# A change to a kernel

A Trainium2 kernel in raw Bass. Each change is traced through the code before it is run; then its result is given, and at the end why.

## The inputs

From the reference program:

~~~python
kernel_name = 'mk_rec_standalone_d1_rec_r8_ed65d7'
~~~

The reference program's inputs, by name, type and shape:

~~~text
r_user_id: int32 [2048]
r_target_tag: int32 [2048]
r_target_artist: int32 [2048]
r_hist_tags: int32 [2048, 200]
r_hist_artists: int32 [2048, 200]
r_seq_lengths: int32 [2048]
L0_rec_hist_weights: float32 [512, 200]
L0_rec_user_table: float32 [12500, 64]
L0_rec_tag_table: float32 [12500, 64]
L0_rec_artist_table: float32 [12500, 64]
L0_rec_att_w0: float32 [80, 256]
L0_rec_att_b0: float32 [80]
L0_rec_att_a0: float32 [1]
L0_rec_att_w1: float32 [40, 80]
L0_rec_att_b1: float32 [40]
L0_rec_att_a1: float32 [1]
L0_rec_att_w2: float32 [1, 40]
L0_rec_att_b2: float32 [1]
L0_rec_mlp_w0: float32 [128, 256]
L0_rec_mlp_b0: float32 [128]
L0_rec_mlp_a0: float32 [1]
L0_rec_mlp_w1: float32 [64, 128]
L0_rec_mlp_b1: float32 [64]
L0_rec_mlp_a1: float32 [1]
L0_rec_mlp_w2: float32 [1, 64]
L0_rec_mlp_b2: float32 [1]
~~~

## The kernel

This version passes the check below. Parts that the changes do not touch are left out, as marked.

~~~python
from contextlib import ExitStack
import concourse.bass as bass
from concourse import mybir
F32 = mybir.dt.float32
I32 = mybir.dt.int32
U32 = mybir.dt.uint32
ALU = mybir.AluOpType
ACT = mybir.ActivationFunctionType
AX_X = mybir.AxisListType.X
P = 128
CHUNK = 4
SLOTS = 2
PASS = CHUNK * SLOTS
MASKED = -1000000000.0
HUGE = 3.0e38
META = 8
def program(nc, lengths, rows, user_table, tag_table, artist_table, a_w0, a_b0, a_a0, a_w1, a_b1, a_a1,
            a_w2, a_b2, m_w0, m_b0, m_a0, m_w1, m_b1, m_a1, m_w2, m_b2, keys_dram, sorted_rows, out):
    B, ROW = rows.shape
    T = ROW - META
    N, E = tag_table.shape
    GROUPS = B // P
    H0, H1 = a_w0.shape[1], a_w1.shape[1]
    M0, M1 = m_w0.shape[1], m_w1.shape[1]
    T //= 2
    PASSES = T // PASS
    COLS = CHUNK * P
    X0, X1 = H0 + 1, H1 + 1
    HALF_P = P // 2
    PAIRS = COLS // 2
    W = E + 1
    assert user_table.shape[0] == N and artist_table.shape[0] == N
    assert 2 * E == P and T % PASS == 0 and X0 <= P and X1 <= HALF_P and CHUNK == 4
    with ExitStack() as ctx:
        def sb(name, shape, dt=F32):
            return ctx.enter_context(nc.sbuf_tensor(name, shape, dt))
        def ps(name, shape):
            return ctx.enter_context(nc.psum_tensor(name, shape, F32))
        def sem(name):
            return ctx.enter_context(nc.semaphore(name))
        def sems(name):
            return [sem(f"{name}{k}") for k in range(SLOTS)]
# ... lines 43 to 50 left out
        signs = sb("signs", [P, B])
        sign_sum = sb("sign_sum", [P, GROUPS])
        rank_f = sb("rank_f", [P, GROUPS])
        rank = sb("rank", [P, GROUPS], U32)
        row_sb = sb("row_sb", [P, GROUPS, ROW], I32)
        wrap = sb("wrap", [P, GROUPS, ROW], I32)
        perm = sb("perm", [P, GROUPS], I32)
# ... lines 58 to 72 stand in the diff
        w_q = sb("w_q", [E + 1, X0])
        w_diff_lo = sb("w_diff_lo", [E, H0])
        w_1 = sb("w_1", [X0, HALF_P])
        w_2 = sb("w_2", [P, 2])
        slopes = sb("slopes", [P, 4])
        coslopes = sb("coslopes", [P, 4])
        mw_0 = sb("mw_0", [P, 2, M0])
        mb_0 = sb("mb_0", [M0, 1])
        mw_1 = sb("mw_1", [M0, M1])
        mb_1 = sb("mb_1", [M1, 1])
        mw_2 = sb("mw_2", [M1 + 1, 1])
        head_idx = sb("head_idx", [P, META], I32)
        head = sb("head", [P, 3, E])
        q_cur = sb("q_cur", [P, E])
# ... lines 87 to 93 stand in the diff
        keys_t = [sb(f"keys_t{k}", [P, COLS]) for k in range(SLOTS)]
        neg_0 = [sb(f"neg_0{k}", [X0, COLS]) for k in range(SLOTS)]
        hid_0 = [sb(f"hid_0{k}", [X0, COLS]) for k in range(SLOTS)]
        neg_1 = [sb(f"neg_1{k}", [P, PAIRS]) for k in range(SLOTS)]
        hid_1 = [sb(f"hid_1{k}", [P, PAIRS]) for k in range(SLOTS)]
        place = [sb(f"place{k}", [P, CHUNK]) for k in range(SLOTS)]
        open_ = [sb(f"open{k}", [P, CHUNK]) for k in range(SLOTS)]
        score = [sb(f"score{k}", [P, CHUNK + 1]) for k in range(SLOTS)]
# ... lines 102 to 121 stand in the diff
        s_key = sem("s_key")
        s_own_keys = sem("s_own_keys")
        s_key_out = sem("s_key_out")
        s_key_row = sem("s_key_row")
        s_walk_sum = sem("s_walk_sum")
        s_users_in = sem("s_users_in")
        s_beats = sem("s_beats")
        s_signs = sem("s_signs")
        s_rank = sem("s_rank")
        s_wrap = sem("s_wrap")
        s_clamped = sem("s_clamped")
# ... lines 133 to 138 stand in the diff
        s_wprep = sem("s_wprep")
# ... lines 140 to 146 stand in the diff
        s_q_t = sem("s_q_t")
        s_state = sem("s_state")
        s_left = sem("s_left")
        s_inv = sem("s_inv")
        s_group = sem("s_group")
        s_stage = sems("s_stage")
        s_got = sems("s_got")
        s_summed = sems("s_summed")
# ... lines 155 to 171 left out
        s_feat_t = sem("s_feat_t")
        s_feat_sb = sem("s_feat_sb")
        s_m0 = sem("s_m0")
        s_mx0 = sem("s_mx0")
        s_mneg0 = sem("s_mneg0")
        s_mhid0 = sem("s_mhid0")
        s_m1 = sem("s_m1")
        s_mx1 = sem("s_mx1")
# ... lines 180 to 189 stand in the diff
        def passes(eng, g):
# ... lines 191 to 240 stand in the diff
        def _(pool):
            pool.iota(tie_own[:, :], [[-1, GROUPS]], base=B - 1, channel_multiplier=-GROUPS,
                      allow_small_or_imprecise_dtypes=True).then_inc(s_const, 1)
            pool.iota(pass_start[:, :], [[PASS, PASSES]], base=0, channel_multiplier=0,
                      allow_small_or_imprecise_dtypes=True).then_inc(s_const, 1)
            pool.iota(group_start[:, :], [[P, GROUPS]], base=0, channel_multiplier=0,
                      allow_small_or_imprecise_dtypes=True).then_inc(s_const, 1)
            for k in range(SLOTS):
                pool.iota(place[k][:, :], [[1, CHUNK]], base=CHUNK * k, channel_multiplier=0,
                          allow_small_or_imprecise_dtypes=True).then_inc(s_const, 1)
            pool.memset(ident[:, :], 0.0).then_inc(s_const, 1)
# ... lines 252 to 257 stand in the diff
                pool.indirect_dma_start(
# ... lines 259 to 268 stand in the diff
                pool.wait_ge(s_head_idx, head_loads)
                for n, (table, col) in enumerate(((user_table, 1), (tag_table, 2), (artist_table, 3))):
                    pool.indirect_dma_start(
# ... lines 272 to 299 stand in the diff
            act.wait_ge(s_ones, 1)
            loads = [
                (w_keys[0:E, 0:H0], a_w0[3 * E:4 * E, :]), (w_keys[E:P, 0:H0], a_w0[E:2 * E, :]),
                (w_diff_hi[E:P, :], a_w0[2 * E:3 * E, :]), (w_diff_lo[:, :], a_w0[2 * E:3 * E, :]),
                (w_q[0:E, 0:H0], a_w0[0:E, :]), (w_q[E:E + 1, 0:H0], a_b0),
                (w_1[0:H0, 0:H1], a_w1), (w_1[H0:X0, 0:H1], a_b1), (w_1[H0:X0, H1:X1], ones[0:1, 0:1]),
# ... lines 306 to 322 left out
            for n, (j0, j1, lo, hi) in enumerate(CLAMPS):
                act.wait_ge(s_wrap, 2 * n + 2)
                act.activation(row_sb[:, j0:j1, lo:hi], row_sb[:, j0:j1, lo:hi], ACT.Relu).then_inc(s_clamped, 1)
            def turn(k, i):
                act.wait_ge(s_turned[k], i + 1)
                act.activation(keys_t[k][:, :], p_t[k][:, :], ACT.Copy).then_inc(s_keys_t[k], 1)
            def relu0(k, i):
                act.wait_ge(s_l0[k], i + 1)
                act.activation(neg_0[k][:, :], p_0[k][0:X0, :], ACT.Relu, scale=-1.0).then_inc(s_neg0[k], 1)
            def relu1(k, i):
                act.wait_ge(s_l1[k], i + 1)
                act.activation(neg_1[k][:, :], p_1[k][:, 0:PAIRS], ACT.Relu, scale=-1.0).then_inc(s_neg1[k], 1)
            def exp(k, i):
                act.wait_ge(s_below[k], i + 1)
                act.activation(prob[k][:, :], below[k][:, :], ACT.Exp).then_inc(s_prob[k], 1)
            def step(k, i, before):
                relu1(*before)
# ... lines 340 to 345 stand in the diff
                act.wait_ge(s_q_turned, g + 1)
                act.activation(q_t[0:E, :], p_q[0:E, 0:P], ACT.Copy).then_inc(s_q_t, 1)
                turn(0, first)
# ... lines 349 to 355 stand in the diff
            act.wait_ge(s_planned, 1)
            group(0, 0, first_end(act), None)
            with act.Fori(1, GROUPS) as g:
                first, end = passes(act, g)
                group(g, first, end, (1, first - 1))
# ... lines 361 to 387 stand in the diff
            def turn(k, i):
                pe.wait_ge(s_keys[k], i + 1)
                for t in range(CHUNK):
                    mm = pe.transpose(p_t[k][:, t * P:(t + 1) * P], keys[k][:, t, 0:P], ident[:, :])
                mm.then_inc(s_turned[k], 1)
            def target(k):
                pe.matmul(p_0[k][0:X0, :], w_q[:, :], q_t[:, :].unsqueeze(1).broadcast_to([E + 1, CHUNK, P]),
                          start=True, stop=False)
            def layer0(k, i):
                pe.wait_ge(s_keys_t[k], i + 1)
                pe.matmul(p_0[k][0:X0, :], w_keys[:, :], keys_t[k][:, :],
                          start=False, stop=True).then_inc(s_l0[k], 1)
            def layer1(k, i):
                by_parity = hid_0[k][:, :].rearrange("h (t s b) -> h s t b", s=2, b=P)
                pe.wait_ge(s_hid0[k], i + 1)
                for s in range(2):
                    mm = pe.matmul(p_1[k][s * HALF_P:(s + 1) * HALF_P, 0:PAIRS], w_1[:, :], by_parity[:, s],
                                   start=True, stop=True)
                mm.then_inc(s_l1[k], 1)
            def layer2(k, i):
                pe.wait_ge(s_hid1[k], i + 1)
                for t in range(0, CHUNK, 2):
                    c = k * CHUNK + t
                    mm = pe.matmul(p_s[:, c:c + 2], hid_1[k][:, t * P // 2:(t + 2) * P // 2], w_2[:, :],
                                   start=True, stop=True)
                mm.then_inc(s_l2[k], 1)
            def step(k, i, before):
                target(k)
                turn(k, i)
# ... lines 417 to 422 stand in the diff
                pe.transpose(p_q[0:E, 0:P], q_cur[:, :], ident[:, :]).then_inc(s_q_turned, 1)
                turn(0, first)
                pe.wait_ge(s_q_t, g + 1)
                target(0)
                layer0(0, first)
# ... lines 428 to 434 stand in the diff
            pe.wait_ge(s_planned, 1)
            group(0, 0, first_end(pe), None)
            with pe.Fori(1, GROUPS) as g:
                first, end = passes(pe, g)
# ... lines 439 to 472 stand in the diff
                ins = dve.memset(tile[:, :], 0.0)
# ... lines 474 to 480 stand in the diff
            dve.memset(ones[:, :], 1.0)
            dve.memset(zeros16[:, :], 0.0).then_inc(s_ones, 1)
            dve.wait_ge(s_len, 16)
            dve.wait_ge(s_const, 3)
            dve.tensor_scalar(full_own[:, :], len_own[:, :], 0.0, float(T), ALU.is_le, ALU.mult).then_inc(s_key, 1)
            dve.tensor_scalar(walk_own[:, :], len_own[:, :], 0.0, float(T), ALU.max, ALU.min).then_inc(s_key, 1)
            dve.wait_ge(s_key, 2)
            dve.tensor_tensor(walk_own[:, :], full_own[:, :], walk_own[:, :], ALU.add).then_inc(s_key, 1)
# ... lines 489 to 492 left out
            dve.tensor_scalar(neg_key[:, :], key_own[:, :], -1.0, None, ALU.mult).then_inc(s_own_keys, 1)
            dve.tensor_tensor(walks[:, :, :], walk_own[:, :].unsqueeze(1).broadcast_to([P, PASSES, GROUPS]),
                              pass_start[:, :].unsqueeze(2).broadcast_to([P, PASSES, GROUPS]), ALU.is_gt) \
                .then_inc(s_plan, 1)
            dve.wait_ge(s_plan, 1)
# ... lines 498 to 507 stand in the diff
            dve.wait_ge(s_plan, 4)
# ... lines 509 to 517 stand in the diff
                if j:
                    dve.wait_ge(s_beats, j)
                dve.tensor_scalar(beats[:, :], key_row[:, :], key_own[:, j:j + 1], 0.0, ALU.is_gt, ALU.add,
                                  accum_out=rank_f[:, j:j + 1]).then_inc(s_beats, 1)
            dve.wait_ge(s_rows, 16)
            for n, (j0, j1, lo, hi) in enumerate(CLAMPS):
                x, y = row_sb[:, j0:j1, lo:hi], wrap[:, j0:j1, lo:hi]
                dve.tensor_scalar(y, x, 0.0, float(N), ALU.is_lt, ALU.mult).then_inc(s_wrap, 1)
                dve.wait_ge(s_wrap, 2 * n + 1)
                dve.scalar_tensor_tensor(x, x, float(N - 1), y, ALU.min, ALU.add).then_inc(s_wrap, 1)
            dve.wait_ge(s_signs, GROUPS - HALF)
            dve.tensor_scalar(rank_f[:, HALF:GROUPS], sign_sum[:, HALF:GROUPS], float(B - 1), 0.5,
                              ALU.add, ALU.mult).then_inc(s_beats, 1)
# ... lines 531 to 533 left out
            dve.tensor_tensor(w_keys[E:P, 0:H0], w_keys[E:P, 0:H0], w_diff_hi[E:P, :], ALU.subtract).then_inc(s_wprep, 1)
            dve.tensor_tensor(w_q[0:E, 0:H0], w_q[0:E, 0:H0], w_diff_lo[:, :], ALU.add).then_inc(s_wprep, 1)
# ... lines 536 to 544 stand in the diff
                dve.tensor_tensor(rows_[:, :, 0:E], rows_[:, :, E:P],
                                  q_cur[:, :].unsqueeze(1).broadcast_to([P, CHUNK, E]), ALU.mult) \
                    .then_inc(s_keys[k], 1)
            def prelu(hid, neg, x, coslope, done):
                dve.scalar_tensor_tensor(hid, neg, coslope, x, ALU.mult, ALU.add).then_inc(done, 1)
            def prelu0(k, i):
                dve.wait_ge(s_neg0[k], i + 1)
                prelu(hid_0[k][:, :], neg_0[k][:, :], p_0[k][0:X0, :], coslopes[0:X0, 0:1], s_hid0[k])
            def prelu1(k, i):
                dve.wait_ge(s_neg1[k], i + 1)
                prelu(hid_1[k][:, :], neg_1[k][:, :], p_1[k][:, 0:PAIRS], coslopes[:, 1:2], s_hid1[k])
            def scores(k, i):
                o = 1 - k
                dve.tensor_scalar(open_[k][:, :], place[k][:, :], left[:, 0:1], HUGE, ALU.is_lt, ALU.mult) \
                    .then_inc(s_open[k], 1)
                dve.wait_ge(s_l2[k], i + 1)
                dve.wait_ge(s_open[k], i + 1)
                dve.scalar_tensor_tensor(score[k][:, 0:CHUNK], open_[k][:, :], MASKED,
# ... lines 563 to 569 stand in the diff
                dve.wait_ge(s_max[k], i + 1)
                dve.tensor_scalar(below[k][:, :], score[k][:, :], score[o][:, CHUNK:CHUNK + 1], None,
                                  ALU.subtract).then_inc(s_below[k], 1)
            def weigh(k, i):
                o = 1 - k
                dve.wait_ge(s_prob[k], i + 1)
                dve.wait_ge(s_sum[o], i + 1)
                if k == SLOTS - 1:
                    dve.wait_ge(s_left, i + 1)
                dve.tensor_tensor(part[k][:, :, :], keys[k][:, :, E:P + 1],
                                  prob[k][:, :].unsqueeze(2).broadcast_to([P, CHUNK + 1, W]), ALU.mult) \
                    .then_inc(s_part[k], 1)
                dve.wait_ge(s_part[k], i + 1)
                dve.tensor_reduce(keys[o][:, CHUNK, E:P + 1], part[k][:, :, :].rearrange("p t e -> p e t"),
                                  AX_X, ALU.add).then_inc(s_sum[k], 1)
            def step(k, i, before):
                fill(k, i)
                prelu1(*before)
# ... lines 588 to 606 stand in the diff
                if before:
                    scores(*before)
# ... lines 609 to 627 stand in the diff
            end = dve.value_load(first_pass[0:1, GROUPS:GROUPS + 1], min_val=2, max_val=GROUPS * PASSES)
            prelu1(1, end - 1)
# ... lines 630 to 646 stand in the diff
    from concourse.bass_utils import run_bass_kernel_spmd as run
    x = {name: np.asarray(a) for name, a in inputs.items()}
    tags, artists = x["r_hist_tags"], x["r_hist_artists"]
    B, T = tags.shape
    hist = np.stack([tags.reshape(B, T // CHUNK, CHUNK), artists.reshape(B, T // CHUNK, CHUNK)], axis=2)
    own = np.stack([x["r_seq_lengths"], x["r_user_id"], x["r_target_tag"], x["r_target_artist"],
                    np.arange(B, dtype=np.int32)] + [np.zeros(B, np.int32)] * (META - 5), axis=1)
# ... lines 654 to 672 left out
    sorted_rows = nc.dram_tensor("sorted_rows", arrays["rows"].shape, I32, kind="Internal").ap()
# ... lines 674 to 677 left out
    return run(nc, [arrays], core_ids=[0]).results[0]["out"].reshape(B)
~~~

## The check

Each version is built for the chip and then run in the instruction-level simulator with its race detector on. The run must end, and the outputs must be finite and agree with the reference within bounds. A version can fail by a data race, a semaphore race, a deadlock, NaN or inf, wrong values, a read of memory that it has not written, or a refusal by the build. The simulator fills memory that was never written with NaN and refuses most reads of bytes that still belong to an earlier tile.

## Change 1, to the kernel above

~~~diff
--- before.py
+++ after.py
@@ -58,15 +58,23 @@
         pass_start = sb("pass_start", [P, PASSES])
         walks = sb("walks", [P, PASSES, GROUPS])
         walk_sum = sb("walk_sum", [P, PASSES])
-        ones = sb("ones", [P, 1])
-        group_start = sb("group_start", [1, GROUPS])
-        users_in = sb("users_in", [1, PASSES])
-        pass_used = sb("pass_used", [1, GROUPS, PASSES])
-        n_pass = sb("n_pass", [1, GROUPS])
+        ones = sb("ones", [P, P])
+        group_start = sb("group_start", [P, GROUPS])
+        users_in = sb("users_in", [P, PASSES])
+        pass_used = sb("pass_used", [P, GROUPS, PASSES])
+        n_pass = sb("n_pass", [P, GROUPS])
         zeros16 = sb("zeros16", [1, GROUPS])
         spare = sb("spare", [1, 8])
         pass_end = sb("pass_end", [1, GROUPS])
         first_pass = sb("first_pass", [1, GROUPS + 1], I32)
+        before_last = sb("before_last", [P, GROUPS])
+        top_len = sb("top_len", [1, GROUPS], I32)
+        top_full = sb("top_full", [1, GROUPS])
+        top_walk = sb("top_walk", [1, GROUPS])
+        rest = sb("rest", [1, GROUPS])
+        slot_rest = sb("slot_rest", [1, SLOTS, GROUPS])
+        rest_number = sb("rest_number", [1, GROUPS], I32)
+        rest_landed = sb("rest_landed", [1, SLOTS, GROUPS], I32)
         ident = sb("ident", [P, P])
         w_keys = sb("w_keys", [P, X0])
         w_diff_hi = sb("w_diff_hi", [P, H0])
@@ -87,7 +95,7 @@
         q_t = sb("q_t", [E + 1, P])
         left = sb("left", [P, 1])
         inv_sum = sb("inv_sum", [P, 1])
-        feat = sb("feat", [P, GROUPS, 4 * E])
+        feat = sb("feat", [P, 4 * E])
         stage = [sb(f"stage{k}", [P, 2 * CHUNK], I32) for k in range(SLOTS)]
         got = [sb(f"got{k}", [P, 2, CHUNK, E]) for k in range(SLOTS)]
         keys = [sb(f"keys{k}", [P, CHUNK + 1, P + 1]) for k in range(SLOTS)]
@@ -102,20 +110,25 @@
         below = [sb(f"below{k}", [P, CHUNK + 1]) for k in range(SLOTS)]
         prob = [sb(f"prob{k}", [P, CHUNK + 1]) for k in range(SLOTS)]
         part = [sb(f"part{k}", [P, CHUNK + 1, W]) for k in range(SLOTS)]
-        feat_t = [sb(f"feat_t{k}", [P, 2, COLS]) for k in range(2)]
-        mx_0 = [sb(f"mx_0{k}", [M0, COLS]) for k in range(2)]
-        mneg_0 = [sb(f"mneg_0{k}", [M0, COLS]) for k in range(2)]
-        mhid_0 = [sb(f"mhid_0{k}", [M0, COLS]) for k in range(2)]
-        mx_1 = [sb(f"mx_1{k}", [M1, COLS]) for k in range(2)]
-        mneg_1 = [sb(f"mneg_1{k}", [M1, COLS]) for k in range(2)]
-        mhid_1 = [sb(f"mhid_1{k}", [M1 + 1, COLS]) for k in range(2)]
-        result = sb("result", [P, GROUPS])
+        feat_t = sb("feat_t", [P, 2, P])
+        mx_0 = sb("mx_0", [M0, P])
+        mneg_0 = sb("mneg_0", [M0, P])
+        mhid_0 = sb("mhid_0", [M0, P])
+        mx_1 = sb("mx_1", [M1, P])
+        mneg_1 = sb("mneg_1", [M1, P])
+        mhid_1 = sb("mhid_1", [M1 + 1, P])
+        exp_z = sb("exp_z", [P, 1])
+        result = sb("result", [P, 1])
+        result_user = sb("result_user", [P, 1], I32)
         p_t = [ps(f"p_t{k}", [P, COLS]) for k in range(SLOTS)]
         p_0 = [ps(f"p_0{k}", [P, COLS]) for k in range(SLOTS)]
         p_1 = [ps(f"p_1{k}", [P, COLS]) for k in range(SLOTS)]
         p_s = ps("p_s", [P, COLS])
         p_q = ps("p_q", [P, COLS])
-        p_m = [p_s, p_q, *p_t]
+        pm_t = p_q[:, P:3 * P]
+        pm_0 = p_q[0:M0, 3 * P:4 * P]
+        pm_1 = p_q[0:M1, P:2 * P]
+        pm_2 = p_q[:, 2 * P:2 * P + 1]
         s_len = sem("s_len")
         s_rows = sem("s_rows")
         s_const = sem("s_const")
@@ -133,6 +146,9 @@
         s_scattered = sem("s_scattered")
         s_plan = sem("s_plan")
         s_planned = sem("s_planned")
+        s_top_len = sem("s_top_len")
+        s_top = sem("s_top")
+        s_rest = sem("s_rest")
         s_perm = sem("s_perm")
         s_zeroed = sem("s_zeroed")
         s_weights = sem("s_weights")
@@ -140,7 +156,7 @@
         s_ones = sem("s_ones")
         s_head_idx = sem("s_head_idx")
         s_head = sem("s_head")
-        s_taken = sem("s_taken")
+        s_left_set = sem("s_left_set")
         s_head_used = sem("s_head_used")
         s_q_cur = sem("s_q_cur")
         s_q_turned = sem("s_q_turned")
@@ -180,10 +196,11 @@
         s_mneg1 = sem("s_mneg1")
         s_mhid1 = sem("s_mhid1")
         s_m2 = sem("s_m2")
+        s_exp_z = sem("s_exp_z")
+        s_denom = sem("s_denom")
         s_result = sem("s_result")
         s_out = sem("s_out")
-        BATCHES = B // COLS
-        assert BATCHES == len(p_m)
+        LANDED = 16 * 2 * CHUNK
         HALF = GROUPS // 2
         CLAMPS = [(0, GROUPS, 2 * T + 1, 2 * T + 4), (0, HALF, 0, 2 * T), (HALF, GROUPS, 0, 2 * T)]
         block = ctx.enter_context(nc.Block())
@@ -191,50 +208,63 @@
             a = eng.value_load(first_pass[0:1, bass.ds(g, 1)], min_val=0, max_val=GROUPS * PASSES)
             b = eng.value_load(first_pass[0:1, bass.ds(g + 1, 1)], min_val=0, max_val=GROUPS * PASSES)
             return a, b
+        def last_pass_landed(eng, g, k):
+            return eng.value_load(rest_landed[0:1, k, bass.ds(g, 1)], min_val=0, max_val=LANDED)
         def first_end(eng):
             return eng.value_load(first_pass[0:1, 1:2], min_val=2, max_val=PASSES)
         @block.sync
         def _(sp):
             sp.dma_start(len_own[:, :], lengths.rearrange("(p j) -> p j", p=P)).then_inc(s_len, 16)
-            sp.dma_start(row_sb[:, :, :], rows.rearrange("(p j) c -> p j c", p=P)).then_inc(s_rows, 16)
             sp.wait_ge(s_own_keys, 1)
             sp.dma_start(keys_dram.rearrange("(p j) -> p j", p=P), key_own[:, :]).then_inc(s_key_out, 16)
             sp.wait_ge(s_key_out, 16)
             sp.dma_start(key_row[:, :], keys_dram.partition_broadcast(P)).then_inc(s_key_row, 16)
+            sp.dma_start(row_sb[:, :, :], rows.rearrange("(p j) c -> p j c", p=P)).then_inc(s_rows, 16)
             sp.wait_ge(s_scattered, 16 * GROUPS)
             sp.wait_ge(s_planned, 1)
-            heads, landed = (sp.alloc_register(name) for name in ("heads", "landed"))
-            sp.reg_mov(heads, 0)
-            sp.reg_mov(landed, 0)
-            def load_head(g, again):
+            heads = sp.alloc_register("heads")
+            landed = [sp.alloc_register(f"landed{k}") for k in range(SLOTS)]
+            staged = sp.alloc_register("staged")
+            for register in (heads, staged, *landed):
+                sp.reg_mov(register, 0)
+            def load_stage(g, number, k, wait):
+                if wait:
+                    sp.wait_ge(s_planned, 1)
+                    sp.wait_ge(s_got[k], landed[k])
+                    sp.wait_ge(s_stage[k], staged)
+                col = number * (2 * PASS)
+                if not isinstance(number, int):
+                    col = nc.s_assert_within(col, 0, (PASSES - 1) * (2 * PASS),
+                                             skip_runtime_bounds_check_because="a group has at most PASSES passes")
+                sp.dma_start(stage[k][:, :], sorted_rows[bass.ds(g * P, P), bass.ds(col + 2 * CHUNK * k, 2 * CHUNK)]) \
+                    .then_inc(s_stage[k], 16)
+            def group(g, first, end):
+                again = not isinstance(first, int)
                 sp.reg_add(heads, heads, 1)
                 sp.wait_ge(s_planned, 1)
                 sp.wait_ge(s_head_used, heads)
-                if again:
-                    sp.wait_ge(s_got[0], landed)
                 sp.dma_start(head_idx[:, :], sorted_rows[bass.ds(g * P, P), 2 * T:2 * T + META]) \
                     .then_inc(s_head_idx, 16)
-            def load_stage(g, col, waits):
                 for k in range(SLOTS):
-                    if k in waits:
-                        sp.wait_ge(s_planned, 1)
-                        sp.wait_ge(s_got[k], landed)
-                    sp.dma_start(stage[k][:, :],
-                                 sorted_rows[bass.ds(g * P, P), bass.ds(col + 2 * CHUNK * k, 2 * CHUNK)]) \
-                        .then_inc(s_stage[k], 16)
-                sp.reg_add(landed, landed, 16 * 2 * CHUNK)
-            def group(g, first, end):
-                again = not isinstance(first, int)
-                load_head(g, again)
-                load_stage(g, 0, range(1, SLOTS) if again else ())
+                    load_stage(g, end - 1 - first, k, again)
+                sp.reg_add(staged, staged, 16)
+                if again:
+                    for k in range(SLOTS):
+                        sp.reg_add(landed[k], landed[k], last_pass_landed(sp, g, k))
+                else:
+                    for k in range(SLOTS):
+                        sp.reg_add(landed[k], landed[k], LANDED)
+                    places = sorted_rows.rearrange("(g p) c -> p g c", p=P)
+                    with nc.allow_non_contiguous_dma(reason="one word per user, once"):
+                        sp.dma_start(top_len[:, :], places[0:1, :, 2 * T]).then_inc(s_top_len, 16)
+                        sp.dma_start(perm[:, :], places[:, :, 2 * T + 4]).then_inc(s_perm, 16)
                 with sp.Fori(first + 1, end) as i:
-                    load_stage(g, nc.s_assert_within((i - first) * (2 * PASS), 2 * PASS, (PASSES - 1) * (2 * PASS),
-                               skip_runtime_bounds_check_because="a group has at most PASSES passes"),
-                               range(SLOTS))
+                    for k in range(SLOTS):
+                        load_stage(g, end - 1 - i, k, True)
+                        sp.reg_add(landed[k], landed[k], LANDED)
+                    sp.reg_add(staged, staged, 16)
             group(0, 0, first_end(sp))
-            with nc.allow_non_contiguous_dma(reason="one word per user, once"):
-                sp.dma_start(perm[:, :], sorted_rows.rearrange("(g p) c -> p g c", p=P)[:, :, 2 * T + 4]) \
-                    .then_inc(s_perm, 16)
+            sp.wait_ge(s_rest, 2)
             with sp.Fori(1, GROUPS) as g:
                 group(g, *passes(sp, g))
         @block.gpsimd
@@ -252,6 +282,7 @@
             pool.wait_ge(s_const, 6)
             pool.affine_select(out=ident[:, :], in_=ident[:, :], compare_op=ALU.not_equal, fill=1.0,
                                base=0, pattern=[[-1, P]], channel_multiplier=1).then_inc(s_const, 1)
+            pool.dma_start(spare[0:1, 7:8], group_start[0:1, 0:1]).then_inc(s_out, 16)
             pool.wait_ge(s_rank, 1)
             pool.wait_ge(s_clamped, 3)
             for j in range(GROUPS):
@@ -259,10 +290,38 @@
                     out=sorted_rows, out_offset=bass.IndirectOffsetOnAxis(ap=rank[:, j:j + 1], axis=0),
                     in_=row_sb[:, j, :], in_offset=None).then_inc(s_scattered, 16)
             head_loads, turn, loads = (pool.alloc_register(name) for name in ("head_loads", "turn", "loads"))
-            for register in (head_loads, turn, loads):
+            results = pool.alloc_register("results")
+            for register in (head_loads, turn, loads, results):
                 pool.reg_mov(register, 0)
             pool.wait_ge(s_planned, 1)
-            with pool.Fori(0, GROUPS) as g:
+            def gather(k, t):
+                for n, table in enumerate((tag_table, artist_table)):
+                    c = n * CHUNK + t
+                    pool.indirect_dma_start(
+                        out=got[k][:, n, t, :], out_offset=None, in_=table,
+                        in_offset=bass.IndirectOffsetOnAxis(ap=stage[k][:, c:c + 1].bitcast(U32), axis=0)) \
+                        .then_inc(s_got[k], 16)
+            def a_pass(positions):
+                pool.reg_add(turn, turn, 1)
+                pool.reg_add(loads, loads, 16)
+                for k in range(SLOTS):
+                    pool.wait_ge(s_planned, 1)
+                    pool.wait_ge(s_stage[k], loads)
+                    pool.wait_ge(s_summed[k], turn)
+                    for t in range(CHUNK):
+                        if positions is None:
+                            gather(k, t)
+                        else:
+                            with pool.If(positions > k * CHUNK + t):
+                                gather(k, t)
+            def scatter_results():
+                pool.reg_add(results, results, 2)
+                pool.wait_ge(s_planned, 1)
+                pool.wait_ge(s_result, results)
+                pool.indirect_dma_start(
+                    out=out, out_offset=bass.IndirectOffsetOnAxis(ap=result_user[:, 0:1].bitcast(U32), axis=0),
+                    in_=result[:, :], in_offset=None).then_inc(s_out, 16)
+            def group(g, scatter):
                 first, end = passes(pool, g)
                 pool.reg_add(head_loads, head_loads, 16)
                 pool.wait_ge(s_planned, 1)
@@ -272,28 +331,20 @@
                         out=head[:, n, :], out_offset=None, in_=table,
                         in_offset=bass.IndirectOffsetOnAxis(ap=head_idx[:, col:col + 1].bitcast(U32), axis=0)) \
                         .then_inc(s_head, 16)
-                with pool.Fori(first, end) as i:
-                    pool.reg_add(turn, turn, 1)
-                    pool.reg_add(loads, loads, 16)
-                    for k in range(SLOTS):
-                        pool.wait_ge(s_planned, 1)
-                        pool.wait_ge(s_stage[k], loads)
-                        pool.wait_ge(s_summed[k], turn)
-                        for n, table in enumerate((tag_table, artist_table)):
-                            for t in range(CHUNK):
-                                c = n * CHUNK + t
-                                pool.indirect_dma_start(
-                                    out=got[k][:, n, t, :], out_offset=None, in_=table,
-                                    in_offset=bass.IndirectOffsetOnAxis(
-                                        ap=stage[k][:, c:c + 1].bitcast(U32), axis=0)).then_inc(s_got[k], 16)
-            pool.wait_ge(s_perm, 16)
-            for g in range(GROUPS):
-                if g % CHUNK == 0:
-                    pool.wait_ge(s_result, g // CHUNK + 1)
-                pool.indirect_dma_start(
-                    out=out, out_offset=bass.IndirectOffsetOnAxis(ap=perm[:, g:g + 1].bitcast(U32), axis=0),
-                    in_=result[:, g:g + 1], in_offset=None).then_inc(s_out, 16)
-            pool.wait_ge(s_out, 16 * GROUPS)
+                if scatter:
+                    a_pass(pool.value_load(rest_number[0:1, bass.ds(g, 1)], min_val=-T, max_val=PASS))
+                else:
+                    a_pass(None)
+                with pool.Fori(first + 1, end):
+                    a_pass(None)
+                if scatter:
+                    scatter_results()
+            group(0, False)
+            pool.wait_ge(s_rest, 1)
+            with pool.Fori(1, GROUPS) as g:
+                group(g, True)
+            scatter_results()
+            pool.wait_ge(s_out, 16 * (GROUPS + 1))
         @block.scalar
         def _(act):
             act.wait_ge(s_zeroed, 1)
@@ -340,6 +391,18 @@
                 turn(k, i)
                 relu0(k, i)
                 exp(*before)
+            def mlp_features(m):
+                act.wait_ge(s_feat_t, m + 1)
+                act.activation(feat_t[:, :, :].rearrange("p h b -> p (h b)"), pm_t, ACT.Copy).then_inc(s_feat_sb, 1)
+            def mlp_relu0(m):
+                act.wait_ge(s_mx0, m + 1)
+                act.activation(mneg_0[:, :], mx_0[:, :], ACT.Relu, scale=-1.0).then_inc(s_mneg0, 1)
+            def mlp_relu1(m):
+                act.wait_ge(s_mx1, m + 1)
+                act.activation(mneg_1[:, :], mx_1[:, :], ACT.Relu, scale=-1.0).then_inc(s_mneg1, 1)
+            def mlp_exp(m):
+                act.wait_ge(s_m2, m + 1)
+                act.activation(exp_z[:, :], pm_2, ACT.Exp, scale=-1.0).then_inc(s_exp_z, 1)
             def group(g, first, end, before):
                 if before:
                     relu1(*before)
@@ -349,7 +412,17 @@
                 relu0(0, first)
                 if before:
                     exp(*before)
-                step(1, first, (0, first))
+                relu1(0, first)
+                turn(1, first)
+                if before:
+                    mlp_features(g - 1)
+                relu0(1, first)
+                if before:
+                    mlp_relu0(g - 1)
+                exp(0, first)
+                if before:
+                    mlp_relu1(g - 1)
+                    mlp_exp(g - 1)
                 with act.Fori(first + 1, end) as i:
                     step(0, i, (1, i - 1))
                     step(1, i, (0, i))
@@ -361,27 +434,14 @@
             end = act.value_load(first_pass[0:1, GROUPS:GROUPS + 1], min_val=2, max_val=GROUPS * PASSES)
             relu1(1, end - 1)
             exp(1, end - 1)
-            def features(b):
-                for h in range(2):
-                    act.wait_ge(s_feat_t, 2 * b + h + 1)
-                    act.activation(feat_t[b % 2][:, h, :], p_t[h][:, :], ACT.Copy).then_inc(s_feat_sb, 1)
-            for b in range(BATCHES):
-                if b == 0:
-                    features(b)
-                act.wait_ge(s_mx0, b + 1)
-                act.activation(mneg_0[b % 2][:, :], mx_0[b % 2][:, :], ACT.Relu, scale=-1.0).then_inc(s_mneg0, 1)
-                if b + 1 < BATCHES:
-                    features(b + 1)
-                act.wait_ge(s_mx1, b + 1)
-                act.activation(mneg_1[b % 2][:, :], mx_1[b % 2][:, :], ACT.Relu, scale=-1.0).then_inc(s_mneg1, 1)
-            for b in range(BATCHES):
-                act.wait_ge(s_m2, b + 1)
-                act.activation(result[:, b * CHUNK:(b + 1) * CHUNK], p_m[b][:, 0:CHUNK], ACT.Sigmoid) \
-                    .then_inc(s_result, 1)
+            mlp_features(GROUPS - 1)
+            mlp_relu0(GROUPS - 1)
+            mlp_relu1(GROUPS - 1)
+            mlp_exp(GROUPS - 1)
         @block.tensor
         def _(pe):
             pe.wait_ge(s_walk_sum, 1)
-            pe.matmul(p_q[0:1, 0:PASSES], ones[:, :], walk_sum[:, :], start=True, stop=True).then_inc(s_users_in, 1)
+            pe.matmul(p_q[:, 0:PASSES], ones[:, :], walk_sum[:, :], start=True, stop=True).then_inc(s_users_in, 1)
             pe.wait_ge(s_const, 7)
             pe.wait_ge(s_wprep, 2)
             pe.wait_ge(s_ones, 1)
@@ -417,6 +477,25 @@
                 layer0(k, i)
                 layer2(*before)
                 layer1(k, i)
+            def mlp_features(m):
+                pe.wait_ge(s_planned, 1)
+                pe.wait_ge(s_group, m + 2)
+                for h in range(2):
+                    mm = pe.transpose(pm_t[:, h * P:(h + 1) * P], feat[:, h * P:(h + 1) * P], ident[:, :])
+                mm.then_inc(s_feat_t, 1)
+            def mlp_layer0(m):
+                pe.wait_ge(s_feat_sb, m + 1)
+                for h in range(2):
+                    mm = pe.matmul(pm_0, mw_0[:, h, :], feat_t[:, h, :], start=h == 0, stop=h == 1)
+                mm.then_inc(s_m0, 1)
+            def mlp_layer1(m):
+                pe.wait_ge(s_mhid0, m + 1)
+                pe.matmul(pm_1, mw_1[:, :], mhid_0[:, :], start=True, stop=True).then_inc(s_m1, 1)
+            def mlp_layer2(m):
+                pe.wait_ge(s_mhid1, m + 1)
+                pe.matmul(pm_2, mhid_1[:, :], mw_2[:, :], start=True, stop=True).then_inc(s_m2, 1)
+                pe.wait_ge(s_planned, 1)
+                pe.wait_ge(s_exp_z, m + 1)
             def group(g, first, end, before):
                 pe.wait_ge(s_planned, 1)
                 pe.wait_ge(s_q_cur, g + 1)
@@ -428,7 +507,18 @@
                 if before:
                     layer2(*before)
                 layer1(0, first)
-                step(1, first, (0, first))
+                target(1)
+                turn(1, first)
+                if before:
+                    mlp_features(g - 1)
+                layer0(1, first)
+                if before:
+                    mlp_layer0(g - 1)
+                layer2(0, first)
+                layer1(1, first)
+                if before:
+                    mlp_layer1(g - 1)
+                    mlp_layer2(g - 1)
                 with pe.Fori(first + 1, end) as i:
                     step(0, i, (1, i - 1))
                     step(1, i, (0, i))
@@ -439,34 +529,10 @@
                 group(g, first, end, (1, first - 1))
             end = pe.value_load(first_pass[0:1, GROUPS:GROUPS + 1], min_val=2, max_val=GROUPS * PASSES)
             layer2(1, end - 1)
-            def features(b):
-                if b:
-                    pe.wait_ge(s_feat_sb, 2 * b)
-                for h in range(2):
-                    for g in range(CHUNK):
-                        mm = pe.transpose(p_t[h][:, g * P:(g + 1) * P],
-                                          feat[:, b * CHUNK + g, h * P:(h + 1) * P], ident[:, :])
-                    mm.then_inc(s_feat_t, 1)
-            pe.wait_ge(s_group, GROUPS)
-            features(0)
-            for b in range(BATCHES):
-                pe.wait_ge(s_feat_sb, 2 * b + 2)
-                for h in range(2):
-                    mm = pe.matmul(p_0[b % 2][0:M0, :], mw_0[:, h, :], feat_t[b % 2][:, h, :],
-                                   start=h == 0, stop=h == 1)
-                mm.then_inc(s_m0, 1)
-                if b + 1 < BATCHES:
-                    if b + 2 == BATCHES:
-                        pe.wait_ge(s_group, GROUPS + 1)
-                    features(b + 1)
-                pe.wait_ge(s_mhid0, b + 1)
-                pe.matmul(p_1[b % 2][0:M1, :], mw_1[:, :], mhid_0[b % 2][:, :], start=True, stop=True) \
-                    .then_inc(s_m1, 1)
-                pe.wait_ge(s_mhid1, b + 1)
-                for g in range(CHUNK):
-                    mm = pe.matmul(p_m[b][:, g:g + 1], mhid_1[b % 2][:, g * P:(g + 1) * P], mw_2[:, :],
-                                   start=True, stop=True)
-                mm.then_inc(s_m2, 1)
+            mlp_features(GROUPS - 1)
+            mlp_layer0(GROUPS - 1)
+            mlp_layer1(GROUPS - 1)
+            mlp_layer2(GROUPS - 1)
         @block.vector
         def _(dve):
             for tile in (w_keys, w_q, w_1, w_2):
@@ -474,7 +540,7 @@
             ins.then_inc(s_zeroed, 1)
             dve.wait_ge(s_zeroed, 1)
             dve.memset(w_q[E:E + 1, H0:X0], 1.0)
-            for tile, row in ((q_t, E), (mhid_1[0], M1), (mhid_1[1], M1)):
+            for tile, row in ((q_t, E), (mhid_1, M1)):
                 dve.memset(tile[row:row + 1, :], 1.0)
             for k in range(SLOTS):
                 dve.memset(keys[k][:, :, P:P + 1], 1.0)
@@ -498,10 +564,10 @@
             dve.wait_ge(s_ones, 1)
             dve.tensor_reduce(walk_sum[:, :], walks[:, :, :], AX_X, ALU.add).then_inc(s_walk_sum, 1)
             dve.wait_ge(s_users_in, 1)
-            dve.tensor_copy(users_in[:, :], p_q[0:1, 0:PASSES]).then_inc(s_plan, 1)
+            dve.tensor_copy(users_in[:, :], p_q[:, 0:PASSES]).then_inc(s_plan, 1)
             dve.wait_ge(s_plan, 2)
-            dve.tensor_tensor(pass_used[:, :, :], users_in[:, :].unsqueeze(1).broadcast_to([1, GROUPS, PASSES]),
-                              group_start[:, :].unsqueeze(2).broadcast_to([1, GROUPS, PASSES]), ALU.is_gt) \
+            dve.tensor_tensor(pass_used[:, :, :], users_in[:, :].unsqueeze(1).broadcast_to([P, GROUPS, PASSES]),
+                              group_start[:, :].unsqueeze(2).broadcast_to([P, GROUPS, PASSES]), ALU.is_gt) \
                 .then_inc(s_plan, 1)
             dve.wait_ge(s_plan, 3)
             dve.tensor_reduce(n_pass[:, :], pass_used[:, :, :], AX_X, ALU.add).then_inc(s_plan, 1)
@@ -509,9 +575,10 @@
             dve.tensor_scalar(n_pass[:, :], n_pass[:, :], 2.0, None, ALU.max).then_inc(s_plan, 1)
             dve.memset(first_pass[:, 0:1], 0).then_inc(s_plan, 1)
             dve.wait_ge(s_plan, 6)
-            dve.tensor_tensor_scan(pass_end[:, :], n_pass[:, :], zeros16[:, :], 0.0, ALU.add, ALU.add) \
+            dve.tensor_scalar(before_last[:, :], n_pass[:, :], -1.0, float(PASS), ALU.add, ALU.mult).then_inc(s_plan, 1)
+            dve.tensor_tensor_scan(pass_end[:, :], n_pass[0:1, :], zeros16[:, :], 0.0, ALU.add, ALU.add) \
                 .then_inc(s_plan, 1)
-            dve.wait_ge(s_plan, 7)
+            dve.wait_ge(s_plan, 8)
             dve.tensor_copy(first_pass[:, 1:GROUPS + 1], pass_end[:, :]).then_inc(s_planned, 1)
             dve.wait_ge(s_key_row, 16)
             for j in range(HALF):
@@ -536,9 +603,14 @@
             dve.tensor_scalar(coslopes[:, :], slopes[:, :], -1.0, 1.0, ALU.mult, ALU.add).then_inc(s_wprep, 1)
             for n, ahead in enumerate((s_head_used, s_group, s_sum[1], *s_summed)):
                 dve.memset(spare[:, n:n + 1], 0.0).then_inc(ahead, 1)
-            def fill(k, i):
+            landed = [dve.alloc_register(f"landed{k}") for k in range(SLOTS)]
+            for register in landed:
+                dve.reg_mov(register, 0)
+            def fill(k, i, adds=LANDED):
                 rows_ = keys[k][:, 0:CHUNK, :]
-                dve.wait_ge(s_got[k], (i + 1) * (16 * 2 * CHUNK))
+                dve.reg_add(landed[k], landed[k], adds)
+                dve.wait_ge(s_planned, 1)
+                dve.wait_ge(s_got[k], landed[k])
                 dve.tensor_tensor(rows_[:, :, E:P], got[k][:, 0, :, :], got[k][:, 1, :, :], ALU.add) \
                     .then_inc(s_summed[k], 1)
                 dve.wait_ge(s_summed[k], i + 2)
@@ -563,7 +635,7 @@
                                          p_s[:, k * CHUNK:(k + 1) * CHUNK], ALU.add, ALU.min) \
                     .then_inc(s_masked[k], 1)
                 if k == SLOTS - 1:
-                    dve.tensor_scalar(left[:, :], left[:, :], -float(PASS), None, ALU.add).then_inc(s_left, 1)
+                    dve.tensor_scalar(left[:, :], left[:, :], float(PASS), None, ALU.add).then_inc(s_left, 1)
                 dve.wait_ge(s_masked[k], i + 1)
                 dve.tensor_reduce(score[o][:, CHUNK:CHUNK + 1], score[k][:, :], AX_X, ALU.max) \
                     .then_inc(s_max[k], 1)
@@ -588,19 +660,39 @@
                 prelu0(k, i)
                 scores(*before)
                 weigh(*before)
+            def mlp_prelu0(m):
+                dve.wait_ge(s_m0, m + 1)
+                dve.tensor_scalar(mx_0[:, :], pm_0, mb_0[:, 0:1], None, ALU.add).then_inc(s_mx0, 1)
+                dve.wait_ge(s_mx0, m + 1)
+                dve.wait_ge(s_mneg0, m + 1)
+                prelu(mhid_0[:, :], mneg_0[:, :], mx_0[:, :], coslopes[0:M0, 2:3], s_mhid0)
+            def mlp_prelu1(m):
+                dve.wait_ge(s_m1, m + 1)
+                dve.tensor_scalar(mx_1[:, :], pm_1, mb_1[:, 0:1], None, ALU.add).then_inc(s_mx1, 1)
+                dve.wait_ge(s_mx1, m + 1)
+                dve.wait_ge(s_mneg1, m + 1)
+                prelu(mhid_1[0:M1, :], mneg_1[:, :], mx_1[:, :], coslopes[0:M1, 3:4], s_mhid1)
+            def mlp_result(m):
+                dve.wait_ge(s_perm, 16)
+                dve.wait_ge(s_out, (m + 1) * 16)
+                dve.tensor_copy(result_user[:, :], perm[:, bass.ds(m, 1)]).then_inc(s_result, 1)
+                dve.wait_ge(s_exp_z, m + 1)
+                dve.tensor_scalar(exp_z[:, :], exp_z[:, :], 1.0, None, ALU.add).then_inc(s_denom, 1)
+                dve.wait_ge(s_denom, m + 1)
+                dve.reciprocal(result[:, :], exp_z[:, :]).then_inc(s_result, 1)
             def finish(g, end):
                 dve.wait_ge(s_sum[1], end + 1)
                 dve.reciprocal(inv_sum[:, :], keys[0][:, CHUNK, P:P + 1]).then_inc(s_inv, 1)
                 dve.wait_ge(s_inv, g + 1)
-                dve.tensor_scalar(feat[:, bass.ds(g, 1), 3 * E:4 * E].rearrange("p a b -> p (a b)"),
+                dve.wait_ge(s_head_used, g + 2)
+                dve.tensor_scalar(feat[:, 3 * E:4 * E],
                                   keys[0][:, CHUNK, E:P], inv_sum[:, 0:1], None, ALU.mult).then_inc(s_group, 1)
             def group(g, first, end, before):
                 dve.wait_ge(s_head, (g + 1) * (16 * 3))
                 dve.tensor_copy(q_cur[:, :], head[:, 1, :]).then_inc(s_q_cur, 1)
-                dve.tensor_copy(feat[:, bass.ds(g, 1), 0:3 * E].rearrange("p a b -> p (a b)"),
-                                head[:, :, :].rearrange("p a b -> p (a b)")).then_inc(s_taken, 1)
                 dve.wait_ge(s_q_cur, g + 1)
-                fill(0, first)
+                adds = [last_pass_landed(dve, g, k) if before else LANDED for k in range(SLOTS)]
+                fill(0, first, adds[0])
                 if before:
                     prelu1(*before)
                 prelu0(0, first)
@@ -609,19 +701,46 @@
                     weigh(*before)
                     finish(g - 1, first)
                 dve.wait_ge(s_group, g + 1)
-                dve.wait_ge(s_taken, g + 1)
                 dve.memset(score[0][:, CHUNK:CHUNK + 1], -HUGE).then_inc(s_state, 1)
                 dve.memset(keys[0][:, CHUNK, E:P + 1], 0.0).then_inc(s_state, 1)
                 dve.wait_ge(s_head_idx, (g + 1) * 16)
-                dve.tensor_copy(left[:, :], head_idx[:, 0:1]).then_inc(s_head_used, 1)
+                dve.tensor_tensor(left[:, :], head_idx[:, 0:1], before_last[:, bass.ds(g, 1)], ALU.subtract) \
+                    .then_inc(s_left_set, 1)
                 dve.wait_ge(s_state, (g + 1) * 2)
-                dve.wait_ge(s_head_used, g + 2)
-                step(1, first, (0, first))
+                dve.wait_ge(s_left_set, g + 1)
+                fill(1, first, adds[1])
+                prelu1(0, first)
+                prelu0(1, first)
+                if before:
+                    mlp_prelu0(g - 1)
+                dve.tensor_copy(feat[:, 0:3 * E], head[:, :, :].rearrange("p a b -> p (a b)")) \
+                    .then_inc(s_head_used, 1)
+                scores(0, first)
+                weigh(0, first)
+                if before:
+                    mlp_prelu1(g - 1)
+                    mlp_result(g - 1)
                 with dve.Fori(first + 1, end) as i:
                     step(0, i, (1, i - 1))
                     step(1, i, (0, i))
             dve.wait_ge(s_planned, 1)
             group(0, 0, first_end(dve), None)
+            dve.wait_ge(s_top_len, 16)
+            dve.tensor_scalar(top_full[:, :], top_len[:, :], 0.0, float(T), ALU.is_le, ALU.mult).then_inc(s_top, 1)
+            dve.tensor_scalar(top_walk[:, :], top_len[:, :], 0.0, float(T), ALU.max, ALU.min).then_inc(s_top, 1)
+            dve.wait_ge(s_top, 2)
+            dve.tensor_tensor(top_walk[:, :], top_walk[:, :], top_full[:, :], ALU.add).then_inc(s_top, 1)
+            dve.wait_ge(s_top, 3)
+            dve.tensor_tensor(rest[:, :], top_walk[:, :], before_last[0:1, :], ALU.subtract).then_inc(s_top, 1)
+            dve.wait_ge(s_top, 4)
+            dve.tensor_copy(rest_number[:, :], rest[:, :]).then_inc(s_rest, 1)
+            for k in range(SLOTS):
+                dve.tensor_scalar(slot_rest[:, k, :], rest[:, :], float(-k * CHUNK), 0.0, ALU.add, ALU.max) \
+                    .then_inc(s_top, 1)
+            dve.wait_ge(s_top, 4 + SLOTS)
+            dve.tensor_scalar(rest_landed[:, :, :], slot_rest[:, :, :], float(CHUNK), float(2 * 16),
+                              ALU.min, ALU.mult).then_inc(s_rest, 1)
+            dve.wait_ge(s_rest, 2)
             with dve.Fori(1, GROUPS) as g:
                 first, end = passes(dve, g)
                 group(g, first, end, (1, first - 1))
@@ -630,17 +749,9 @@
             scores(1, end - 1)
             weigh(1, end - 1)
             finish(GROUPS - 1, end)
-            for b in range(BATCHES):
-                for x, xs, neg, hid, bias, cos, s_x, s_xs, s_neg, s_hid in (
-                        (p_0, mx_0, mneg_0, mhid_0, mb_0, coslopes[0:M0, 2:3], s_m0, s_mx0, s_mneg0, s_mhid0),
-                        (p_1, mx_1, mneg_1, mhid_1, mb_1, coslopes[0:M1, 3:4], s_m1, s_mx1, s_mneg1, s_mhid1)):
-                    m = xs[0].shape[0]
-                    dve.wait_ge(s_x, b + 1)
-                    dve.tensor_scalar(xs[b % 2][:, :], x[b % 2][0:m, :], bias[:, 0:1], None, ALU.add) \
-                        .then_inc(s_xs, 1)
-                    dve.wait_ge(s_xs, b + 1)
-                    dve.wait_ge(s_neg, b + 1)
-                    prelu(hid[b % 2][0:m, :], neg[b % 2][:, :], xs[b % 2][:, :], cos, s_hid)
+            mlp_prelu0(GROUPS - 1)
+            mlp_prelu1(GROUPS - 1)
+            mlp_result(GROUPS - 1)
 def kernel(**inputs):
     import numpy as np
     import concourse.bacc as bacc
~~~

### Trace

1. The diff, hunk by hunk.
- Buffers: `ones`, `group_start`, `users_in`, `pass_used`, `n_pass` grow to 128 partitions; `feat`, the MLP tiles and `result` shrink to one group.
- PSUM: `pm_t`, `pm_0`, `pm_1`, `pm_2` are slices of `p_q`, one bank.
- New semaphores: `s_top_len`, `s_top`, `s_rest`, `s_left_set`, `s_exp_z`, `s_denom`.
- SP: stages load last pass first; `landed[k]`, `staged`; the `s_got[0]` wait before the `head_idx` load goes.
- Pool: a `spare` DMA primes `s_out`; conditional gathers; per-group scatter.
- ACT, PE, DVE: the MLP of group g-1 is interleaved into the first pass of group g.
- DVE: the `feat[:, 0:3 * E]` copy moves and now increments `s_head_used`; `s_taken` goes; the `rest` plan follows group 0.

2. Shapes. E=64, COLS=512. The old `BATCHES == len(p_m)` gives B=2048, GROUPS=16. LANDED=128. `p_q` is 512 fp32, one bank: columns 0:128 target, `pm_t` 128:384, `pm_0` 384:512, `pm_1` 128:256, `pm_2` column 256. All in range.

3. Bank `p_q`, group 1 (m=0).
- ACT copies `p_q[0:E, 0:P]` and increments `s_q_t`; PE waits `s_q_t >= 2` before its `mlp_features(0)`.
- PE transposes, `s_feat_t`=1; ACT reads `pm_t`, `s_feat_sb`=1; PE writes `pm_0`, `s_m0`=1; DVE reads, `s_mx0`=1, later `s_mhid0`=1; PE writes `pm_1`, `s_m1`=1; DVE reads, `s_mhid1`=1; PE writes `pm_2`; ACT reads, `s_exp_z`=1.
- PE waits `s_exp_z >= m + 1`, so the next group's transpose into `p_q` follows that read. Each hand-over has a wait.
- In `mlp_layer0`, `start=h == 0` opens the group and no other matmul lies between its two halves.

4. `feat`, now single. DVE writes columns 0:192 for group g after `mlp_prelu0(g - 1)`, whose `s_m0` wait follows `s_feat_sb` and `s_feat_t`, so PE has read the old contents. `finish(g)` waits `s_head_used >= g + 2`, then increments `s_group`; PE waits `s_group >= m + 2` (primer 1, plus finish(0) gives 2). Both column ranges are complete before the transposes.

5. `head` and `head_idx` rewrites. SP waits `s_head_used >= g + 1`; value g+1 comes from the `feat` copy of group g-1. That copy follows the wait on `s_left_set`, so the DVE read of `head_idx` is done. The Pool gathers that read `head_idx` finished at `s_head`, which DVE waited on. The `q_cur` copy was waited on via `s_q_cur`. Pool rewrites `head` only after `s_head_idx`, which closes this chain without the removed `s_got[0]` wait.

6. Is there a cycle in the interleave? PE order in the first pass: features, layer0(1), mlp_layer0, layer2(0), layer1(1), mlp_layer1, mlp_layer2. ACT: turn(1), features, relu0(1), mlp_relu0, exp(0), mlp_relu1, mlp_exp. DVE: fill(1), prelu1(0), prelu0(1), mlp_prelu0, scores(0), weigh(0), mlp_prelu1, mlp_result.
- DVE `scores(0)` needs PE `layer2(0)`, which needs `prelu1(0)`, earlier on DVE.
- ACT `exp(0)` needs `scores(0)`; `mlp_prelu0` needs `mlp_relu0`, which precedes `exp(0)`.
- PE `mlp_layer2` needs `mlp_prelu1`, which needs `mlp_relu1`, after `exp(0)`. Every arrow points forward.

7. `s_out` and `s_result`. The primer gives 16. `mlp_result(0)` waits 16, `mlp_result(1)` waits 32, the scatter of result 0. Pool scatters result g-1 at the end of group g, waiting `s_result >= 2g`. `mlp_result(g)` runs in group g+1 on DVE, and that group's gathers come after that scatter in Pool's program, which needed only `mlp_result(g - 1)`. At most one DMA is in flight on `s_out`: scatter m waits on `s_result`, which follows the wait for (m+1)·16. The total is 16·17=272, as waited. The rewrite of `exp_z` by `mlp_exp(m + 1)` follows `s_m2`; the reciprocal of m lies a whole group earlier on DVE, behind later waited instructions.

8. The primer DMA. It reads `group_start[0:1, 0:1]` after `pool.wait_ge(s_const, 6)`. It writes `spare[0, 7]`; DVE's memsets write columns 0 to 4. The bytes are disjoint.

9. Counts on `s_got`. Group 0 gathers everything: 128 per slot per pass on Pool, SP and DVE. For group g≥1 Pool gathers position t when rest > 4k+t, two DMAs, 32. DVE and SP add min(max(rest−4k,0),4)·32.
- rest=6: slot 0 128, slot 1 64, matching t=0,1.
- rest=−3 (two-pass minimum): both add 0, nothing is gathered, and `got` still holds rows from group 0 or later, finite.
- Pool waits `s_rest >= 1`, SP and DVE `s_rest >= 2`; the writers are DVE copies.

10. The gap with zero gathers. With adds=0, `fill` passes on the old count; SP then reloads `stage[k]` at once, hence the new `s_stage[k] >= staged` wait. Can the second load's increments mislead Pool? Pool waits `s_stage[k] >= loads`, say 16n. SP issues load n+1 after it has seen 16n, and no Pool event precedes it when no gather ran. The count passes through 16n fully landed before more arrive, so a wait for 16n is met by load n only. SP runs at most one load further, since the pass after has real gathers. Pool reads no `stage` bytes in the skipped pass.

11. `s_rest >= 1` on Pool. The first increment comes from the `rest_number` copy and the second from `rest_landed`, both on DVE, with `s_top >= 6` waited between them. The Trainium skill, page "PSUM — Partial Sum Buffer", gives VectorE's queue as strict FIFO. Value 1 means `rest_number`. `s_result` is waited only at even values, both increments.

12. `before_last` is written on all partitions before `s_plan >= 8` and `s_planned`; `s_plan` counts 1, 2, 3, 4, 5, 6, then 7, 8. `n_pass[0:1, :]` matches `zeros16`. The iota on `group_start[:, :]` has `channel_multiplier=0`, equal on every partition.

13. Masking in reverse. `left` = length − 8(n−1), plus 8 after each slot-1 `scores`. Position 4k+t is open when below `left`. With n=3, length 20: 4, 12, 20 for passes 2, 1, 0. The first walked pass may be fully masked at −1e9; the maximum rises later and exp of the difference zeroes the carry. For length ≤ 0 every score is the mask value, the walk is T, rest=8, all rows gathered, uniform weights. `top_len` is row 0 of each group, the longest walk if rank sorts descending; the key lines 489 to 492 are left out.

14. Sigmoid as 1/(1+exp(−z)) overflows only for z below about −88.

15. The moved `row_sb` load still has `s_rows >= 16` on DVE, which comes after `s_key_row`. `top_len` and `perm` read `sorted_rows` after `s_scattered`.

16. Weighing. No certain fault appears. The riskiest new accesses are the shared `p_q` bank, closed by `pe.wait_ge(s_exp_z, m + 1)`, and the skipped-gather pass, closed by `sp.wait_ge(s_stage[k], staged)`. A semaphore report around that pass is the remaining possibility. The forecast is a pass.

Verdict before the run: it passes the check (chance of passing: 62 in 100).

### Result

The version passed the check.

## Why change 1 passed

A near version failed with a data race:

~~~text
RaceCondition: Single-core race (core 0)
WRITE(stage1) without proper synchronization with prior op WRITE(stage1) that updates s_stage1 to 416, but this WRITE only waited on s_stage1 >= 400. Both are SDMA packets (numbered per (queue, engine) ring, over the whole run, in the order their producers registered them): prior is packets on HWDGE queue of SP (qSPDynamicHW) engines 0,1,2,3,4,5,6,7,8,9,10,11,12,13,14,15 (#59 on engine 0); current is packets on HWDGE queue of SP (qSPDynamicHW) engines 0,1,2,3,4,5,6,7,8,9,10,11,12,13,14,15 (#61 on engine 0): same ring (engine 0), but no packet from #59 up to (not including) #61 carries DMB or W [cut]
[cut]
~~~

From that version to this one:

~~~diff
--- before.py
+++ after.py
@@ -225,5 +225,6 @@
             heads = sp.alloc_register("heads")
             landed = [sp.alloc_register(f"landed{k}") for k in range(SLOTS)]
-            for register in (heads, *landed):
+            staged = sp.alloc_register("staged")
+            for register in (heads, staged, *landed):
                 sp.reg_mov(register, 0)
             def load_stage(g, number, k, wait):
@@ -231,4 +232,5 @@
                     sp.wait_ge(s_planned, 1)
                     sp.wait_ge(s_got[k], landed[k])
+                    sp.wait_ge(s_stage[k], staged)
                 col = number * (2 * PASS)
                 if not isinstance(number, int):
@@ -246,4 +248,5 @@
                 for k in range(SLOTS):
                     load_stage(g, end - 1 - first, k, again)
+                sp.reg_add(staged, staged, 16)
                 if again:
                     for k in range(SLOTS):
@@ -260,4 +263,5 @@
                         load_stage(g, end - 1 - i, k, True)
                         sp.reg_add(landed[k], landed[k], LANDED)
+                    sp.reg_add(staged, staged, 16)
             group(0, 0, first_end(sp))
             sp.wait_ge(s_rest, 2)
@@ -279,4 +283,5 @@
             pool.affine_select(out=ident[:, :], in_=ident[:, :], compare_op=ALU.not_equal, fill=1.0,
                                base=0, pattern=[[-1, P]], channel_multiplier=1).then_inc(s_const, 1)
+            pool.dma_start(spare[0:1, 7:8], group_start[0:1, 0:1]).then_inc(s_out, 16)
             pool.wait_ge(s_rank, 1)
             pool.wait_ge(s_clamped, 3)
@@ -599,5 +604,4 @@
             for n, ahead in enumerate((s_head_used, s_group, s_sum[1], *s_summed)):
                 dve.memset(spare[:, n:n + 1], 0.0).then_inc(ahead, 1)
-            dve.memset(spare[:, 7:8], 0.0).then_inc(s_out, 16)
             landed = [dve.alloc_register(f"landed{k}") for k in range(SLOTS)]
             for register in landed:
~~~

The fragile place is the reload of `stage[k]` after a pass that gathers nothing. For the first pass of group g≥1, `landed[k]` grows by min(max(rest−4k,0),4)·32, which is 0 for slot 1 whenever rest ≤ 4. Then `sp.wait_ge(s_got[k], landed[k])` is already met, and SP issues the next load into the same bytes with no gather in between.

The near version lacked `sp.wait_ge(s_stage[k], staged)`. Its message shows two writes of `stage1`: the prior raises `s_stage1` to 416 (load 26, 26·16), the later one was ordered only behind 400 (load 25). Load 26 is likely such a skipped first pass; the message does not name the group.

The rule comes from the Trainium skill, page "DMA: Bandwidth & Descriptors": on one queue a later descriptor may finish its write before an earlier one, and only the full completion count orders them. The message agrees. On a chip the older indices could land last (not run).

With the fix, `staged` holds 16 per pass already issued, 416 at that load, so SP waits for load 26 to land. In the original kernel every pass gathered 128 per slot, so the `s_got[k]` wait implied that the previous load had landed. The simulator pass settles nothing about the chip.

The trace in hindsight. The forecast was right. Step 10 decided it: it found the zero-gather pass and named `s_stage[k] >= staged` as the closing wait. It argued mainly about counts misleading Pool; the hazard shown by the near run is write after write on `stage1`.

Step 1 is false on `ones`: it was already `[P, 1]`, so it grows from 1 to 128 columns, and only the other four grow to 128 partitions. Step 9 is loose where it calls both writers DVE copies: `rest_landed` is written by a `tensor_scalar`. Neither touches the forecast. The rest=−3 of step 9 holds as an example: the walk is 1 to T, so with `before_last` = 8, rest is at least −7.

Step 13 rested on the left-out key lines for a descending sort; step 2 took B=2048 from the removed assert. The pass agrees with the descending sort for these inputs and ends the doubt of step 16 about a semaphore report; it does not show B, which the printed shape of `r_hist_tags`, [2048, 200], gives.

To carry over. When a consumer's DMAs become conditional, check each producer wait that counted their completions with a count of zero: the reload of that buffer then needs a wait that proves the previous load complete, such as one on that load's completion semaphore.
